# Expert-slot scatter-adds ordered per expert through four completion semaphores, with wider gathered rows

A Trainium2 kernel in raw Bass, reviewed for correctness before it was run.

## The reference

~~~python
import numpy as np
import jax
import jax.numpy as jnp
def _softmax(x, axis=-1):
    return jax.nn.softmax(x, axis=axis)
def _gelu(x):
    return jax.nn.gelu(x, approximate=True)
def _silu(x):
    return jax.nn.silu(x)
def _sigmoid(x):
    return jax.nn.sigmoid(x)
def _layernorm(x, axis=-1, eps=1e-05):
    m = jnp.mean(x, axis=axis, keepdims=True)
    v = jnp.var(x, axis=axis, keepdims=True)
    return (x - m) / jnp.sqrt(v + eps)
def _scatter_add(tgt, idx, src, axis=0):
    return tgt.at[idx].add(src)
def _segment_sum(src, seg, n):
    return jax.ops.segment_sum(src, seg, n)
kernel_name = 'mk_flamingo_gated_d1_seqx_r2_960585'
def setup_inputs(seed: int=0):
    np.random.seed(seed)
    _w = jnp.asarray
    def _rec_inputs():
        import jax
        import jax.numpy as jnp
        _rk = jax.random.key(seed)
        x = 0.0003765 + 1 * jax.random.normal(jax.random.fold_in(_rk, 1), (8, 512, 1024), jnp.float32)
        _lenS = 512 - jax.random.randint(jax.random.fold_in(_rk, 7), (8,), 0, max(1, 512 // 4) + 1, jnp.int32)
        _lenS2 = 512 - jax.random.randint(jax.random.fold_in(_rk, 8), (8,), 0, max(1, 512 // 4) + 1, jnp.int32)
        _ctx_2048P = jax.random.normal(jax.random.fold_in(_rk, 11), (8, 16, 1024), jnp.float32)
        _ctx_2048c = jax.random.dirichlet(jax.random.fold_in(_rk, 511), 0.3 * jnp.ones((16,), jnp.float32), (8, 512))
        _ctx_2048t = jnp.einsum('bsk,bkd->bsd', _ctx_2048c, _ctx_2048P)
        _ctx_2048t = _ctx_2048t * jax.lax.rsqrt(jnp.mean(jnp.square(_ctx_2048t)) + 1e-12) * 0.953939
        ctx_2048 = -0.000292821 + 1.00034 * (_ctx_2048t + 0.3 * jax.random.normal(jax.random.fold_in(_rk, 611), (8, 512, 1024), jnp.float32))
        _g = jax.random.normal(jax.random.fold_in(_rk, 9001), (2, 1), jnp.float32)
        _g = jnp.sign(_g) * jnp.maximum(jnp.abs(_g), 1.0) + (_g == 0) * 1.0
        g_xattn = _g[0]
        g_ffn = _g[1]
        return (x, ctx_2048, g_xattn, g_ffn)
    x, ctx_2048, g_xattn, g_ffn = _rec_inputs()
    def _L0_xattn_setup():
        import jax, jax.numpy as jnp
        import numpy as np
        key = jax.random.key(seed)
        k1, k2, k3, k4, k5 = jax.random.split(key, 5)
        B, D_MODEL, L = (2, 512, 1024)
        HEAD_DIM = 8
        H = D_MODEL // HEAD_DIM
        return {'k': jax.random.normal(k1, (B, D_MODEL, L), dtype=jnp.float32), 'v': jax.random.normal(k2, (B, D_MODEL, L), dtype=jnp.float32), 'q': jax.random.normal(k3, (B, D_MODEL, L), dtype=jnp.float32), 'ssm_kernel': jax.random.normal(k4, (H, L), dtype=jnp.float32), 'D': jax.random.normal(k5, (H,), dtype=jnp.float32), 'head_dim': HEAD_DIM}
    _L0_xattn_all = _L0_xattn_setup()
    _L0_xattn_in = {k: v for k, v in _L0_xattn_all.items() if k in ('ssm_kernel', 'D')}
    del _L0_xattn_all
    def _L0_ffn_setup():
        import jax, jax.numpy as jnp
        import numpy as np
        B, S, H = (4, 1024, 1024)
        E = 8
        F = H // E
        TOPK = 2
        LORA_R = 16
        LORA_SCALE = 1.0
        key = jax.random.key(seed)
        ks = jax.random.split(key, 7)
        x = jax.random.normal(ks[0], (B, S, H), dtype=jnp.float32)
        G = jax.random.normal(ks[1], (H, E), dtype=jnp.float32)
        gate_w = jax.random.normal(ks[2], (E, F, H), dtype=jnp.float32) * np.float32(np.sqrt(2.0 / H))
        up_w = jax.random.normal(ks[3], (E, F, H), dtype=jnp.float32) * np.float32(np.sqrt(2.0 / H))
        down_w = jax.random.normal(ks[4], (E, H, F), dtype=jnp.float32) * np.float32(np.sqrt(2.0 / F))
        lora_A = jax.random.normal(ks[5], (E, LORA_R, H), dtype=jnp.float32) * np.float32(np.sqrt(2.0 / H))
        lora_B = jax.random.normal(ks[6], (E, H, LORA_R), dtype=jnp.float32) * np.float32(np.sqrt(2.0 / LORA_R))
        return {'x': x, 'G': G, 'gate_w': gate_w, 'up_w': up_w, 'down_w': down_w, 'lora_A': lora_A, 'lora_B': lora_B}
    _L0_ffn_all = _L0_ffn_setup()
    _L0_ffn_in = {k: v for k, v in _L0_ffn_all.items() if k in ('G', 'gate_w', 'up_w', 'down_w', 'lora_A', 'lora_B')}
    del _L0_ffn_all
    return {'x': x, 'ctx_2048': ctx_2048, 'g_xattn': g_xattn, 'g_ffn': g_ffn, 'L0_xattn_ssm_kernel': _L0_xattn_in['ssm_kernel'], 'L0_xattn_D': _L0_xattn_in['D'], 'L0_ffn_G': _L0_ffn_in['G'], 'L0_ffn_gate_w': _L0_ffn_in['gate_w'], 'L0_ffn_up_w': _L0_ffn_in['up_w'], 'L0_ffn_down_w': _L0_ffn_in['down_w'], 'L0_ffn_lora_A': _L0_ffn_in['lora_A'], 'L0_ffn_lora_B': _L0_ffn_in['lora_B']}
def reference(x, ctx_2048, g_xattn, g_ffn, L0_xattn_ssm_kernel, L0_xattn_D, L0_ffn_G, L0_ffn_gate_w, L0_ffn_up_w, L0_ffn_down_w, L0_ffn_lora_A, L0_ffn_lora_B):
    import jax
    import jax.numpy as jnp
    def _L0_xattn_ref(k, v, q, ssm_kernel, D, head_dim):
        import jax, jax.numpy as jnp
        import numpy as np
        B, HD, L = k.shape
        H = HD // head_dim
        fft_size = 2 * L
        k_ = k.reshape(B, H, head_dim, L)
        v_ = v.reshape(B, H, head_dim, L)
        q_ = q.reshape(B, H, head_dim, L)
        kv = jnp.einsum('bhil,bhjl->bijhl', k_, v_)
        kv_f = jnp.fft.rfft(kv, n=fft_size)
        kernel_f = jnp.fft.rfft(ssm_kernel, n=fft_size)
        y = jnp.fft.irfft(kv_f * kernel_f, n=fft_size)[..., :L]
        out = y + kv * D[None, None, None, :, None]
        out = jnp.einsum('bijhl,bhil->bjhl', out, q_)
        out = jnp.transpose(out, (0, 2, 1, 3)).reshape(B, H * head_dim, L)
        return out.astype(k.dtype)
    def _L0_ffn_ref(x, G, gate_w, up_w, down_w, lora_A, lora_B):
        import jax, jax.numpy as jnp
        import numpy as np
        B, S, H = (4, 1024, 1024)
        E = 8
        F = H // E
        TOPK = 2
        LORA_R = 16
        LORA_SCALE = 1.0
        scores = jax.nn.softmax(jnp.einsum('bsh,he->bse', x, G), axis=-1)
        value, indices = jax.lax.top_k(scores, TOPK)
        onehot = jax.nn.one_hot(indices, E, dtype=value.dtype)
        w = jnp.einsum('bsk,bske->bse', value, onehot)
        gate = jax.nn.silu(jnp.einsum('bsh,efh->bsef', x, gate_w))
        up = jnp.einsum('bsh,efh->bsef', x, up_w)
        gated = gate * up
        out = jnp.einsum('bsef,bse,ehf->bsh', gated, w, down_w)
        lr = jnp.einsum('bsh,erh->bser', x, lora_A)
        out = out + LORA_SCALE * jnp.einsum('bser,bse,ehr->bsh', lr, w, lora_B)
        return out
    x = x + jnp.tanh(g_xattn[0]) * _L0_xattn_ref(ctx_2048, ctx_2048, _layernorm(x, axis=-1), L0_xattn_ssm_kernel, L0_xattn_D, 8)
    x = x + jnp.tanh(g_ffn[0]) * _L0_ffn_ref(_layernorm(x, axis=-1), L0_ffn_G, L0_ffn_gate_w, L0_ffn_up_w, L0_ffn_down_w, L0_ffn_lora_A, L0_ffn_lora_B)
    return x
_drawn_inputs = setup_inputs
def setup_inputs(seed=0):
    import zlib
    import numpy as np
    out = dict(_drawn_inputs(seed))
    spreads = {}
    factors = {}
    for name, (base, spread) in spreads.items():
        noise = np.random.default_rng([zlib.crc32(name.encode()), seed]).standard_normal(out[name].shape)
        drawn = base * np.exp(spread * noise) if base else spread * noise
        out[name] = jnp.asarray(drawn.astype(out[name].dtype))
    for name, factor in factors.items():
        out[name] = (out[name] * factor).astype(out[name].dtype)
    return out
~~~

## The kernel before

This version passed the check below.

Parts that the change does not touch are left out, as marked.

~~~python
from contextlib import ExitStack
import concourse.bass as bass
from concourse import mybir
F32 = mybir.dt.float32
F32R = mybir.dt.float32r
ALU = mybir.AluOpType
ACT = mybir.ActivationFunctionType
AX = mybir.AxisListType
P = 128
B, CH, L = 8, 512, 1024
HD = 8
NH = CH // HD
HT = 2
CT = HT * HD
NT = CH // CT
NC = L // P
IB = HD * B
WR = IB + IB // 2
ND = 4
YC = ND * IB + IB // 2
FULL = ND * IB
SK = IB + B
ZS = ND + 1
ZC = ZS * 2 * IB
KW = L + P
KS = KW - 3 * P
TW, SW = 6 * P, 5 * P
NP = NC // 2
ORDER = (1, 2, 3, 0)
EPS = 1e-5
HALF = 512
E, F, R = 8, 128, 16
ST = 32
KF = 2 * F + R
WC = NC * KF + L
WQ = E * WC // NT
BQ = R * L // P * E // NT
WT = WQ + BQ
TOKENS = NT * P
GT = 4
LANDED = 32 * NT // E + 48
SLOTS = 2 * TOKENS // P + E - 1
SG = SLOTS + 1
RW = L + E
NB = 4
BACK = SLOTS // NB
def view(ap, dims, shift=0):
    return bass.AP(tensor=ap.tensor, offset=ap.offset + shift, ap=[list(ap.ap[0])] + [list(d) for d in dims])
class Constants:
    def __init__(self, nc, ctx, g_xattn, g_ffn, ident, order, utri, ones, iota, grid, number):
        sb = lambda n, s: ctx.enter_context(nc.sbuf_tensor("const_" + n, s, F32))
        self.g_xattn, self.g_ffn = sb("g_xattn", [P, 1]), sb("g_ffn", [P, 1])
        self.ident, self.utri, self.ones = sb("ident", [P, P]), sb("utri", [P, P]), sb("ones", [P, P])
        self.order = sb("order", [P, E])
        self.iota = sb("iota", [P, P])
        self.grid = sb("grid", [P, SG])
        self.number = sb("number", [P, NT + 1])
        self.first = [(self.ident, ident), (self.g_xattn, g_xattn)]
        self.later = [(self.g_ffn, g_ffn), (self.order, order), (self.utri, utri), (self.ones, ones), (self.iota, iota),
                      (self.grid, grid), (self.number, number)]
def attend(nc, logits, constants, x_d, c_d, k_d, dskip_d, ag_d, w_d, khi_d, klo_d, kshi_d, kslo_d, out_d, normed_d, whi_d, wlo_d):
    ctx = ExitStack()
    with ctx:
        sb = lambda n, s, dt=F32: ctx.enter_context(nc.sbuf_tensor(n, s, dt))
        sem = lambda n: ctx.enter_context(nc.semaphore(n))
# ... lines 66 to 96 left out
        dcol = sb("dcol", [NH, 1])
        gt = sb("gt", [P, 1])
        epsc = sb("epsc", [P, 1])
        sum1 = sb("sum1", [P, 1])
# ... lines 101 to 111 left out
        Y = [ctx.enter_context(nc.psum_tensor(f"Y{s}", [P, 2, HALF], F32)) for s in range(2)]
        OP = ctx.enter_context(nc.psum_tensor("OP", [P, L], F32))
        XP = ctx.enter_context(nc.psum_tensor("XP", [P, L], F32))
# ... lines 115 to 160 left out
        with nc.Block() as block:
            @block.sync
            def _(eng):
# ... lines 164 to 190 left out
                def body(i, p, first=False, last=False):
# ... lines 192 to 203 left out
                    if not first:
                        eng.wait_ge(n2_done, i)
                        eng.dma_start(normed_d[i - 1, :, 0:L], n2[1 - p][:]).then_inc(n2_out[1 - p], 16)
                    eng.wait_ge(wlo_done, i + 1)
                    if not last:
# ... lines 209 to 223 left out
                eng.wait_ge(n2_done, NT)
                eng.dma_start(normed_d[NT - 1, :, 0:L], n2[1][:]).then_inc(n2_out[1], 16)
                for p in range(2):
                    eng.wait_ge(x_out[p], 16 * (NT // 2))
# ... lines 228 to 231 left out
            def _(eng):
                def products(i, h, half, p, have):
# ... lines 234 to 245 left out
                    nc.gpsimd.tensor_tensor(kv[:, c0:c0 + NC // 2, FULL:YC],
                                            cT[p][:, h, c0:c0 + NC // 2, 0:IB // 2],
                                            cT[p][:, h, c0:c0 + NC // 2, IB // 2:IB], ALU.mult).then_inc(kv_done, 1)
                def difference(n):
                    eng.wait_ge(square_done, 2 * n + 1)
                    if not (isinstance(n, int) and n < 1):
                        eng.wait_ge(diffhi_done, n)
                    nc.gpsimd.tensor_tensor(diff[:], kv[:, 0:2, :], kv[:, 2:4, :], ALU.subtract).then_inc(diff_done, 1)
                def low_kv(n, h):
                    for half in range(2):
# ... lines 256 to 264 left out
                def low_w(i):
                    eng.wait_ge(whi_done, i + 1)
                    nc.gpsimd.tensor_tensor(w_lo[:], w_raw[:], w_hi[:].bitcast(F32), ALU.subtract).then_inc(wlo_done, 1)
                def head(i, p, h, have):
                    products(i, h, 0, p, have)
# ... lines 270 to 289 left out
            def _(eng):
# ... lines 291 to 381 left out
                eng.wait_ge(const_in, 48)
                nc.scalar.activation(gt[:], gate[:], ACT.Tanh).then_inc(gate_ready, 1)
                nc.scalar.copy(ag_parts[:, :, 0, :], ag[:]).then_inc(ag_split, 1)
                root(0, 0, 16)
# ... lines 386 to 421 left out
            def _(eng):
                def multiply(i, p, h, n):
# ... lines 424 to 431 left out
                    if n in (1, 2):
                        eng.wait_ge(common_done, 2 * i + h + 1)
                        nc.vector.tensor_tensor(y, y, common[h][:], (ALU.add, ALU.subtract)[n - 1]).then_inc(joined, 1)
                        eng.wait_ge(joined, 4 * i + 2 * h + n)
                    q = qT[p][:, h, 2 * r:2 * r + 2, :]
# ... lines 437 to 443 left out
                    nc.vector.tensor_tensor(view(zz, [[ZC, 2], [IB, 2], [2, IB // 2]], (ND - 1) * 2 * IB + 1),
                                            view(y, [[HALF, 2], [0, 2], [1, IB // 2]], FULL),
                                            view(q, [[WR, 2], [IB // 2, 2], [1, IB // 2]], IB // 2),
                                            ALU.mult).then_inc(z_done, 1)
                def total(i, p, h, n):
                    s, r = n % 2, ORDER[n]
# ... lines 450 to 452 left out
                    nc.vector.tensor_reduce(oT[p][:, 2 * r:2 * r + 2, h * IB:(h + 1) * IB],
                                            view(z[s][:], [[ZC, 2], [2, IB], [2 * IB, ZS], [1, 2]]), AX.XY,
                                            ALU.add).then_inc(sum_done, 1)
                def invert(i):
                    eng.wait_ge(sd_done, 5 * i + 4)
                    nc.vector.reciprocal(rs[:], sd[:]).then_inc(st_done, 1)
                def residual(i, p):
                    eng.wait_ge(o_ready, i + 1)
# ... lines 461 to 464 left out
                    nc.vector.scalar_tensor_tensor(out=x_new[p][:], in0=OP[:], scalar=gt[:, 0:1],
                                                   in1=x_nat[p][:], op0=ALU.mult,
                                                   op1=ALU.add, accum_out=sum2[:]).then_inc(res_done, 1)
                def invert2(i):
                    eng.wait_ge(n2sd_done, 4 * i + 3)
                    nc.vector.reciprocal(rs2[:], sd2[:]).then_inc(n2st_done, 1)
                def low_n2(i):
                    eng.wait_ge(n2hi_done, i + 1)
                    nc.vector.tensor_tensor(n2_lo[:], XP[:].rearrange("p (c n) -> p c n", c=NC), n2_hi[:].bitcast(F32),
                                            ALU.subtract).then_inc(n2lo_done, 1)
                def take_lr(i):
# ... lines 476 to 478 left out
                    eng.wait_ge(small_done, i + 1)
                    nc.vector.tensor_tensor(to, XP[:, 0:E], p_small[:], ALU.add).then_inc(lr_done, 1)
                nc.vector.memset(epsc[:], EPS)
                eng.wait_ge(k_in, 32)
                nc.vector.tensor_tensor(krow[:, P - 1:P], krow[:, P - 1:P], dcol[:], ALU.add).then_inc(k_sum, 1)
                nc.vector.tensor_tensor(ksum, krow[:, P:P + KS], krow[:, 3 * P:3 * P + KS], ALU.add).then_inc(ks_sum, 1)
                eng.wait_ge(khi_done, 1)
                nc.vector.tensor_tensor(krow_lo, krow, krow_hi.bitcast(F32), ALU.subtract).then_inc(klo_done, 1)
                eng.wait_ge(kshi_done, 1)
                nc.vector.tensor_tensor(ksum_lo, ksum, ksum_hi.bitcast(F32), ALU.subtract).then_inc(kslo_done, 1)
                eng.wait_ge(klo_done, 1)
                eng.wait_ge(kslo_done, 1)
                nc.vector.memset(z[0][:], 0.0)
                nc.vector.memset(z[1][:], 0.0).then_inc(z_zero, 1)
                eng.wait_ge(z_zero, 1)
                invert(0)
                eng.wait_ge(gate_ready, 1)
                eng.wait_ge(ag_split, 1)
                nc.vector.tensor_tensor(ag_parts[:, :, 1, :], ag[:], ag_parts[:, :, 0, :].bitcast(F32), ALU.subtract).then_inc(ag_split, 1)
                def body(i, p, k, first=False, last=False):
                    if not first:
# ... lines 500 to 640 left out
                transpose_o(NT - 1, 1)
                project(NT - 2)
                transpose_n2(NT - 1, 1)
                project(NT - 1)
class Chosen:
    def __init__(self, nc, ctx):
        sb = lambda n, s, dt=F32: ctx.enter_context(nc.sbuf_tensor(n, s, dt))
        U32 = mybir.dt.uint32
        self.token, self.dest = sb("token", [P, SG], U32), sb("dest", [P, SG], U32)
        self.own = sb("own", [P, SG, E])
        self.table = sb("table", [P, 2, SG], mybir.dt.int32)
        self.ends = sb("ends", [P, E], mybir.dt.int32)
class Weights:
    def __init__(self, nc, ctx):
        sb = lambda n, s, dt=F32: ctx.enter_context(nc.sbuf_tensor(n, s, dt))
        self.hi = sb("wt_hi", [P, 2, WC], F32R)
        self.lo = sb("wt_lo", [P, 2, WC], F32R)
        self.lb = ctx.enter_context(nc.sbuf_tensor("lora_b", [P, 2, L], F32R))
        self.landed = ctx.enter_context(nc.semaphore("weights_landed"))
        self.lb_zero = ctx.enter_context(nc.semaphore("lb_zero"))
        self.packed = ctx.enter_context(nc.semaphore("packed"))
# ... lines 662 to 678 left out
class Rows:
    def __init__(self, nc, ctx):
        self.buffer = [ctx.enter_context(nc.sbuf_tensor(f"slot_rows{p}", [P, RW], F32)) for p in range(NB)]
        self.landed = [ctx.enter_context(nc.semaphore(f"rows_landed{p}")) for p in range(NB)]
    def gather(self, eng, keep, normed_d, k):
        eng.indirect_dma_start(out=self.buffer[k % NB][:], out_offset=None, in_=normed_d,
                               in_offset=bass.IndirectOffsetOnAxis(ap=keep.token[:, k:k + 1], axis=0)) \
            .then_inc(self.landed[k % NB], 16)
def route_tokens(nc, keep, weights, rows, logits, constants, normed_d, whi_d, wlo_d, bhi_d, blo_d, weight_d, spare_d):
    ctx = ExitStack()
    with ctx:
        sb = lambda n, s, dt=F32: ctx.enter_context(nc.sbuf_tensor(n, s, dt))
        sem = lambda n: ctx.enter_context(nc.semaphore(n))
        ps = lambda n, s: ctx.enter_context(nc.psum_tensor(n, s, F32))
        I32 = mybir.dt.int32
        ident, utri, ones = constants.ident, constants.utri, constants.ones
        utri_r, ones_r = sb("utri_r", [P, P], F32R), sb("ones_r", [P, P], F32R)
        order, iota, grid, number = constants.order, constants.iota, constants.grid, constants.number
        gate, gt = constants.g_ffn, sb("gt2", [P, 1])
        sc, ta, tb = sb("sc", [P, NT, E]), sb("ta", [P, NT, E]), sb("tb", [P, NT, E])
        wt = sb("wt", [P, NT, E])
        oh = [sb(f"oh{c}", [P, NT, E]) for c in range(2)]
        chosen = sb("chosen", [P, NT, E], F32R)
        sums = sb("sums", [P, E], F32R)
        col, top = sb("col", [P, NT]), [sb(f"top{c}", [P, NT]) for c in range(2)]
        nt, cum = sb("nt", [P, E]), sb("cum", [P, E + 1])
        nti = sb("nti", [P, E], I32)
        place, slot_i, row_i = sb("place", [P, 2, NT]), sb("slot_i", [P, 2, NT], I32), sb("row_i", [P, 2, NT], I32)
        slot_f, row_f = sb("slot_f", [P, 2, NT]), sb("row_f", [P, 2, NT])
        is_row = sb("is_row", [P, 2, NT, P], F32R)
        is_slot = sb("is_slot", [P, 2, NT, SG])
        groups = sb("groups", [P, NT // GT, E], F32R)
        slot_number = sb("slot_number", [P, 2, NT, SG], F32R)
        ended = sb("ended", [P, SG, E])
        expert, spare = sb("expert", [P, SG]), sb("spare", [P, SG])
        CNT, IDX = ps("CNT", [P, HALF]), ps("IDX", [P, HALF])
        TOT = CNT[:, NT * E:(NT + 1) * E]
        misc = sem("misc")
        rt = sem("rt")
        ex_done = sem("ex_done")
        cnt_done = sem("cnt_done")
        num_done = sem("num_done")
        token_done = sem("token_done")
        idx_done = sem("idx_done")
        weight_out, spare_out = sem("weight_out"), sem("spare_out")
        at = {}
        with nc.Block() as block:
            @block.vector
            def _(eng):
                n = [0]
                V = nc.vector
                def link(ins, name=None):
                    n[0] += 1
                    at[name] = n[0]
                    ins.then_inc(rt, 1)
                    eng.wait_ge(rt, n[0])
                def step(ins, name):
                    n[0] += 1
                    at[name] = n[0]
                    ins.then_inc(rt, 1)
                def tokens(c):
                    return c.rearrange("p (t o) -> p t o", o=1).to_broadcast([P, NT, E])
                def experts(c):
                    return c.rearrange("p (o e) -> p o e", o=1).to_broadcast([P, NT, E])
                V.memset(weights.lb[:].bitcast(F32), 0.0).then_inc(weights.lb_zero, 1)
                lg = logits[:]
                link(V.tensor_reduce(col[:], lg, AX.X, ALU.max))
                link(V.tensor_tensor(sc[:], lg, tokens(col[:]), ALU.subtract), "logits")
                eng.wait_ge(ex_done, 1)
                link(V.tensor_reduce(col[:], sc[:], AX.X, ALU.add))
                link(V.reciprocal(col[:], col[:]))
                link(V.tensor_tensor(sc[:], sc[:], tokens(col[:]), ALU.mult))
                for c, left in enumerate((sc, ta)):
                    link(V.tensor_reduce(top[c][:], left[:], AX.X, ALU.max))
                    link(V.tensor_tensor(tb[:], left[:], tokens(top[c][:]), ALU.is_equal))
                    link(V.tensor_tensor(tb[:], tb[:], experts(order[:]), ALU.mult))
                    link(V.tensor_reduce(col[:], tb[:], AX.X, ALU.max))
                    link(V.tensor_tensor(oh[c][:], tb[:], tokens(col[:]), ALU.is_equal))
                    if c == 0:
                        link(V.scalar_tensor_tensor(out=ta[:], in0=oh[0][:], scalar=-2.0, in1=sc[:],
                                                    op0=ALU.mult, op1=ALU.add))
                link(V.tensor_tensor(chosen[:], oh[0][:], oh[1][:], ALU.add))
                with nc.allow_low_precision("counts up to 32 are exact"):
                    link(V.tensor_reduce(groups[:], chosen[:].bitcast(F32).rearrange("p (g t) e -> p g e t", t=GT), AX.X, ALU.add))
                    link(V.tensor_reduce(sums[:], groups[:].bitcast(F32).rearrange("p g e -> p e g"), AX.X, ALU.add), "chosen")
                eng.wait_ge(misc, 3)
                link(V.scalar_tensor_tensor(out=wt[:], in0=chosen[:].bitcast(F32), scalar=gt[:, 0:1], in1=sc[:],
                                            op0=ALU.mult, op1=ALU.mult), "weights")
                link(V.memset(cum[:], 0.0))
                eng.wait_ge(cnt_done, 1)
                link(V.tensor_scalar(nti[:], TOT, float(P - 1), float(P), ALU.add, ALU.max))
                link(V.tensor_scalar(nti[:], nti[:], P.bit_length() - 1, None, ALU.logical_shift_right))
                link(V.tensor_copy(nt[:], nti[:]))
                for e in range(E):
                    link(V.tensor_tensor(cum[:, e + 1:e + 2], cum[:, e:e + 1], nt[:, e:e + 1], ALU.add))
                start, end = cum[:, 0:E], cum[:, 1:E + 1]
                link(V.tensor_scalar(nt[:], start, float(P), None, ALU.mult))
                link(V.tensor_tensor(sc[:], CNT[:, 0:NT * E].rearrange("p (t e) -> p t e", t=NT), experts(nt[:]), ALU.add))
                for c in range(2):
                    link(V.tensor_tensor(tb[:], oh[c][:], sc[:], ALU.mult))
                    link(V.tensor_reduce(place[:, c, :], tb[:], AX.X, ALU.add))
                link(V.tensor_copy(slot_i[:], place[:]))
                V.tensor_scalar(row_i[:], slot_i[:], P - 1, None, ALU.bitwise_and)
                link(V.tensor_scalar(slot_i[:], slot_i[:], P.bit_length() - 1, None, ALU.logical_shift_right))
                V.tensor_copy(row_f[:], row_i[:])
                link(V.tensor_copy(slot_f[:], slot_i[:]))
                for c in range(2):
                    step(V.tensor_tensor(is_slot[:, c], slot_f[:, c, :].rearrange("p (t o) -> p t o", o=1).to_broadcast([P, NT, SG]),
                                         grid[:].rearrange("p (o s) -> p o s", o=1).to_broadcast([P, NT, SG]), ALU.is_equal),
                         "slot%d" % c)
                    for half in range(2):
                        part = slice(half * NT // 2, (half + 1) * NT // 2)
                        step(V.tensor_tensor(is_row[:, c, part],
                                             row_f[:, c, part].rearrange("p (t o) -> p t o", o=1).to_broadcast([P, NT // 2, P]),
                                             iota[:].rearrange("p (o n) -> p o n", o=1).to_broadcast([P, NT // 2, P]),
                                             ALU.is_equal), "row%d%d" % (c, half))
                link(V.tensor_tensor(ended[:], grid[:].rearrange("p (s o) -> p s o", o=1).to_broadcast([P, SG, E]),
                                     end.rearrange("p (o e) -> p o e", o=1).to_broadcast([P, SG, E]), ALU.is_ge))
                link(V.tensor_reduce(expert[:], ended[:], AX.X, ALU.add))
                link(V.tensor_scalar(expert[:], expert[:], float(E - 1), None, ALU.min))
                link(V.tensor_copy(keep.table[:, 0, :], expert[:]))
                link(V.tensor_scalar(keep.table[:, 1, :], keep.table[:, 0, :], 1, None, ALU.bitwise_and))
                V.tensor_copy(keep.ends[:], end)
                V.tensor_tensor(keep.own[:], expert[:].rearrange("p (s o) -> p s o", o=1).to_broadcast([P, SG, E]),
                                iota[:, 0:E].rearrange("p (o e) -> p o e", o=1).to_broadcast([P, SG, E]), ALU.is_equal)
                eng.wait_ge(idx_done, 1)
                V.tensor_scalar(keep.token[:], IDX[:, 0:SG], -1.0, 0.0, ALU.add, ALU.max).then_inc(token_done, 1)
                link(V.tensor_scalar(spare[:], IDX[:, 0:SG], 0.0, number[:, NT:NT + 1], ALU.is_equal, ALU.mult))
                V.scalar_tensor_tensor(out=keep.dest[:], in0=IDX[:, 0:SG], scalar=-1.0, in1=spare[:], op0=ALU.add, op1=ALU.add)
            @block.sync
            def _(eng):
                eng.wait_ge(weights.lb_zero, 1)
                eng.dma_start(spare_d, normed_d[0:P, 0:L]).then_inc(spare_out, 16)
                for e in range(2):
                    weights.load(eng, whi_d, wlo_d, e)
                eng.wait_ge(rt, at["weights"])
                eng.dma_start(weight_d, wt[:]).then_inc(weight_out, 16)
                for e in range(2):
                    weights.pack(eng, whi_d, bhi_d, e)
# ... lines 818 to 827 left out
            @block.scalar
            def _(eng):
                eng.wait_ge(rt, at["logits"])
                nc.scalar.activation(sc[:], sc[:], ACT.Exp).then_inc(ex_done, 1)
                nc.scalar.copy(utri_r[:], utri[:]).then_inc(misc, 1)
                nc.scalar.copy(ones_r[:], ones[:]).then_inc(misc, 1)
                nc.scalar.activation(gt[:], gate[:], ACT.Tanh).then_inc(misc, 1)
            @block.gpsimd
            def _(eng):
                for c in range(2):
                    eng.wait_ge(rt, at["slot%d" % c])
                    for half in range(2):
                        part = slice(half * NT // 2, (half + 1) * NT // 2)
                        nc.gpsimd.tensor_tensor(slot_number[:, c, part], is_slot[:, c, part],
                                                number[:, part].rearrange("p (t o) -> p t o", o=1).to_broadcast([P, NT // 2, SG]),
                                                ALU.mult).then_inc(num_done, 1)
                eng.wait_ge(weight_out, 16)
                eng.wait_ge(token_done, 1)
                for k in range(NB):
                    rows.gather(eng, keep, normed_d, k)
            @block.tensor
            def _(eng):
                eng.wait_ge(misc, 3)
                eng.wait_ge(rt, at["chosen"])
                flat = chosen[:].rearrange("p t e -> p (t e)")
                nc.tensor.matmul(CNT[:, 0:NT * E], utri_r[:], flat, start=True, stop=False)
                grouped = CNT[:, 0:NT * E].rearrange("p (g t e) -> p g t e", t=GT, e=E)
                by_group = chosen[:].rearrange("p (g t) e -> p g t e", t=GT)
                for s in range(1, GT):
                    nc.tensor.matmul(grouped[:, :, s:GT, :], ones_r[:], by_group[:, :, 0:GT - s, :], start=False, stop=False)
                for s in range(1, NT // GT):
                    nc.tensor.matmul(grouped[:, s:NT // GT], ones_r[:],
                                     groups[:, 0:NT // GT - s, :].rearrange("p g (o e) -> p g o e", o=1)
                                     .to_broadcast([P, NT // GT - s, GT, E]), start=False, stop=s == NT // GT - 1)
                nc.tensor.matmul(TOT, ones_r[:], sums[:], start=True, stop=True).then_inc(cnt_done, 1)
                for c in range(2):
                    for half in range(2):
                        eng.wait_ge(num_done, 2 * c + half + 1)
                        eng.wait_ge(rt, at["row%d%d" % (c, half)])
                        for t in range(half * NT // 2, (half + 1) * NT // 2):
                            mm = nc.tensor.matmul(IDX[:, 0:SG], is_row[:, c, t, :], slot_number[:, c, t, :],
                                                  start=c == 0 and t == 0, stop=c == 1 and t == NT - 1)
                mm.then_inc(idx_done, 1)
def experts_on_slots(nc, keep, constants, weights, rows, whi_d, wlo_d, bhi_d, blo_d, normed_d, rows_d):
    ctx = ExitStack()
    with ctx:
        sb = lambda n, s, dt=F32: ctx.enter_context(nc.sbuf_tensor(n, s, dt))
        sem = lambda n: ctx.enter_context(nc.semaphore(n))
        ps = lambda n, s: ctx.enter_context(nc.psum_tensor(n, s, F32))
        ident = constants.ident
        xr, xr_in = rows.buffer, rows.landed
        xt_hi = [sb(f"xu_hi{p}", [P, NC, P], F32R) for p in range(2)]
        xt_lo = [sb(f"xu_lo{p}", [P, NC, P], F32R) for p in range(2)]
        h = [sb(f"h{p}", [P, 2 * F]) for p in range(2)]
        ht_hi = [sb(f"ht_hi{p}", [P, 2 * P], F32R) for p in range(2)]
        ht_lo = [sb(f"ht_lo{p}", [P, P], F32R) for p in range(2)]
        made = [sb(f"made{p}", [P, L]) for p in range(NB)]
        wrow = [sb(f"wrow{p}", [P, 1]) for p in range(NB)]
        own_weight = [sb(f"own_weight{p}", [P, E]) for p in range(NB)]
        XT = ps("XU", [P, L])
        GU = [ps(f"GU{p}", [P, HALF]) for p in range(2)]
        HT = ps("HT", [P, HALF])
        D = [ps(f"DD{c}", [P, HALF]) for c in range(2)]
        xt_ready, xhi_done, xlo_done = sem("xt_ready3"), sem("xhi_done3"), sem("xlo_done3")
        gu_ready = sem("gu_ready")
        h_zero, lr_done = sem("h_zero"), sem("lr_done3")
        silu_done, h_done = sem("silu_done"), sem("h_done")
        ht_ready, hhi_done, hlo_done = sem("ht_ready"), sem("hhi_done"), sem("hlo_done")
        d_ready = sem("d_ready")
        d_out = [sem(f"d_out{c}") for c in range(2)]
        wrow_done = sem("wrow_done")
        scattered = sem("scattered")
        def table(kind, k):
            return keep.table[0:1, kind, bass.ds(k, 1)]
        with nc.Block() as block:
            @block.sync
            def _(eng):
                eng.wait_ge(weights.packed, 32 * E)
                for x in range(2, E):
                    eng.wait_ge(d_ready, eng.value_load(keep.ends[0:1, x - 2:x - 1], min_val=1, max_val=SLOTS))
                    weights.load_b(eng, bhi_d, blo_d, x)
                    weights.load(eng, whi_d, wlo_d, x, singly=True)
            @block.gpsimd
            def _(eng):
                def scatter(k):
                    eng.wait_ge(d_out[0], k + 1)
                    eng.wait_ge(d_out[1], k + 1)
                    if k:
                        eng.wait_ge(scattered, 16 * k)
                    eng.indirect_dma_start(out=rows_d,
                                           out_offset=bass.IndirectOffsetOnAxis(ap=keep.dest[:, k:k + 1], axis=0),
                                           in_=made[k % NB][:], in_offset=None, compute_op=ALU.add).then_inc(scattered, 16)
                for k in range(SLOTS):
                    if k + NB < SLOTS:
                        eng.wait_ge(xt_ready, k + 1)
                        eng.wait_ge(wrow_done, k + 1)
                        rows.gather(eng, keep, normed_d, k + NB)
                    if k:
                        scatter(k - 1)
                scatter(SLOTS - 1)
                eng.wait_ge(scattered, 16 * SLOTS)
            @block.scalar
            def _(eng):
                def high(k, p):
                    eng.wait_ge(xt_ready, k + 1)
                    if not (isinstance(k, int) and k < 2):
                        eng.wait_ge(gu_ready, k - 1)
                    nc.scalar.copy(xt_hi[p][:], XT[:].rearrange("p (c n) -> p c n", c=NC)).then_inc(xhi_done, 1)
                def slot(k, q, first=False, last=False):
                    p = q % 2
# ... lines 938 to 944 left out
                    nc.scalar.activation(h[p][:, 0:F], GU[p][:, 0:F], ACT.Silu).then_inc(silu_done, 1)
                    if not first:
                        copy_out(k - 1, (q - 1) % NB)
                    eng.wait_ge(ht_ready, k + 1)
                    nc.scalar.copy(ht_hi[p][:], HT[:, 0:2 * P]).then_inc(hhi_done, 1)
                def copy_out(k, q):
                    eng.wait_ge(d_ready, k + 1)
                    eng.wait_ge(wrow_done, k + 1)
                    if not (isinstance(k, int) and k < NB):
                        eng.wait_ge(scattered, 16 * (k - NB + 1))
                    nc.scalar.mul(made[q][:, 0:HALF], D[0][:], wrow[q][:, 0:1]).then_inc(d_out[0], 1)
                high(0, 0)
                eng.wait_ge(h_zero, 1)
                slot(0, 0, first=True)
                for q in range(1, NB):
                    slot(q, q)
                with eng.Fori(1, BACK) as j:
                    for q in range(NB):
                        slot(NB * j + q, q)
                for k in range(NB * BACK, SLOTS):
                    slot(k, k % NB, last=k == SLOTS - 1)
                copy_out(SLOTS - 1, (SLOTS - 1) % NB)
            @block.vector
            def _(eng):
                def row_weight(k, q):
                    eng.wait_ge(xr_in[q], 4 * (k - q) + 16)
                    if not (isinstance(k, int) and k < NB):
                        eng.wait_ge(d_out[0], k - NB + 1)
                        eng.wait_ge(d_out[1], k - NB + 1)
                        eng.wait_ge(wrow_done, k - NB + 1)
                    at = slice(k, k + 1) if isinstance(k, int) else bass.ds(k, 1)
                    nc.vector.scalar_tensor_tensor(out=own_weight[q][:], in0=xr[q][:, L:RW], scalar=1.0,
                                                   in1=keep.own[:, at, :].rearrange("p o e -> p (o e)"), op0=ALU.mult,
                                                   op1=ALU.mult, accum_out=wrow[q][:]).then_inc(wrow_done, 1)
                def lows(k, p):
                    eng.wait_ge(xhi_done, k + 1)
                    nc.vector.tensor_tensor(xt_lo[p][:], XT[:].rearrange("p (c n) -> p c n", c=NC),
                                            xt_hi[p][:].bitcast(F32), ALU.subtract).then_inc(xlo_done, 1)
                def copy_out(k, q):
                    eng.wait_ge(d_ready, k + 1)
                    eng.wait_ge(wrow_done, k + 1)
                    if not (isinstance(k, int) and k < NB):
                        eng.wait_ge(scattered, 16 * (k - NB + 1))
                    nc.vector.tensor_scalar(made[q][:, HALF:L], D[1][:], wrow[q][:, 0:1], None, ALU.mult).then_inc(d_out[1], 1)
                def slot(k, q, first=False, last=False):
                    p = q % 2
                    if not last:
                        lows(k + 1, 1 - p)
                    row_weight(k, q)
                    eng.wait_ge(silu_done, k + 1)
                    nc.vector.tensor_tensor(h[p][:, 0:F], GU[p][:, F:2 * F], h[p][:, 0:F], ALU.mult).then_inc(h_done, 1)
                    if not first:
                        copy_out(k - 1, (q - 1) % NB)
                    eng.wait_ge(hhi_done, k + 1)
                    nc.vector.tensor_tensor(ht_lo[p][:], HT[:, 0:P], ht_hi[p][:, 0:P].bitcast(F32), ALU.subtract)
                    nc.vector.tensor_tensor(ht_hi[p][ST:2 * ST, P:2 * P], HT[ST:2 * ST, P:2 * P],
                                            ht_hi[p][ST:2 * ST, P:2 * P].bitcast(F32), ALU.subtract).then_inc(hlo_done, 1)
                for p in range(2):
                    last = nc.vector.memset(h[p][:, F:2 * F], 0.0)
                last.then_inc(h_zero, 1)
                lows(0, 0)
                slot(0, 0, first=True)
                for q in range(1, NB):
                    slot(q, q)
                with eng.Fori(1, BACK) as j:
                    for q in range(NB):
                        slot(NB * j + q, q)
                for k in range(NB * BACK, SLOTS):
                    slot(k, k % NB, last=k == SLOTS - 1)
                copy_out(SLOTS - 1, (SLOTS - 1) % NB)
            @block.tensor
            def _(eng):
                def transposes(k, q):
# ... lines 1018 to 1020 left out
                    for c in range(NC):
                        mm = nc.tensor.transpose(XT[:, c * P:(c + 1) * P], xr[q][:, c * P:(c + 1) * P], ident[:])
                    mm.then_inc(xt_ready, 1)
                def first_product(k, p, odd):
# ... lines 1025 to 1063 left out
                def read_table(k, p):
                    eng.reg_load(loaded, table(0, k))
                    eng.reg_alu(expert[p], loaded, 0, ALU.max)
                    eng.reg_load(parity[p], table(1, k))
                def finish(k, p):
                    second_product(k, p, eng.snap(parity[p], min_val=0, max_val=1))
                def slot(k, q, first=False, last=False):
                    p = q % 2
                    if not last:
                        transposes(k + 1, (q + 1) % NB)
                    e = eng.snap(expert[p], min_val=0, max_val=E - 1)
                    odd = eng.snap(parity[p], min_val=0, max_val=1)
                    eng.wait_ge(weights.landed, LANDED * e + LANDED)
                    first_product(k, p, odd)
# ... lines 1078 to 1085 left out
                for q in range(1, NB):
                    slot(q, q)
                with eng.Fori(1, BACK) as j:
                    for q in range(NB):
                        slot(NB * j + q, q)
# ... lines 1091 to 1093 left out
def build(nc, x, c, k, dskip, g1, g2, ident, ag, w, order, utri, ones, iota, grid, number, out):
    dram = lambda n, s: nc.dram_tensor(n, s, F32).ap()
# ... lines 1096 to 1100 left out
    with ExitStack() as ctx:
        logits = ctx.enter_context(nc.sbuf_tensor("logits", [P, NT, E], F32))
# ... lines 1103 to 1110 left out
def kernel(**inputs):
# ... lines 1112 to 1143 left out
    ins = [nc.dram_tensor("in_" + n, v.shape, mybir.dt.from_np(v.dtype), kind="ExternalInput").ap() for n, v in arrays.items()]
    out = nc.dram_tensor("out", (NT + 1, P, L), F32, kind="ExternalOutput").ap()
# ... lines 1146 to 1150 left out
~~~

## The change

The scatter-adds of finished expert slots used to run one after another, each waiting for the one before. Slots of one expert never hold the same token, so the counts that a scatter waits for on the completion semaphores now cover only the scatters of earlier experts; fully empty trailing slots, which all hit the spare rows, still wait for every earlier one. The routing stage computes a table `keep.need` with the required count for each of four semaphores, and the GpSimd queue loads these counts into registers. Rows of `normed_d` also grow from `L + E` to `L + 2 * E` columns, with the extra columns zeroed.

~~~diff
--- before.py
+++ after.py
@@ -40,9 +40,9 @@
 GT = 4
 LANDED = 32 * NT // E + 48
 SLOTS = 2 * TOKENS // P + E - 1
 SG = SLOTS + 1
-RW = L + E
+RW = L + 2 * E
 NB = 4
 BACK = SLOTS // NB
 def view(ap, dims, shift=0):
     return bass.AP(tensor=ap.tensor, offset=ap.offset + shift, ap=[list(ap.ap[0])] + [list(d) for d in dims])
@@ -646,8 +646,11 @@
     def __init__(self, nc, ctx):
         sb = lambda n, s, dt=F32: ctx.enter_context(nc.sbuf_tensor(n, s, dt))
         U32 = mybir.dt.uint32
         self.token, self.dest = sb("token", [P, SG], U32), sb("dest", [P, SG], U32)
+        self.need = sb("need", [P, NB, SG], mybir.dt.int32)
+        self.opened = sb("opened", [1, NB, E])
+        self.scattered = [ctx.enter_context(nc.semaphore(f"scattered{b}")) for b in range(NB)]
         self.own = sb("own", [P, SG, E])
         self.table = sb("table", [P, 2, SG], mybir.dt.int32)
         self.ends = sb("ends", [P, E], mybir.dt.int32)
 class Weights:
@@ -695,9 +698,9 @@
         utri_r, ones_r = sb("utri_r", [P, P], F32R), sb("ones_r", [P, P], F32R)
         order, iota, grid, number = constants.order, constants.iota, constants.grid, constants.number
         gate, gt = constants.g_ffn, sb("gt2", [P, 1])
         sc, ta, tb = sb("sc", [P, NT, E]), sb("ta", [P, NT, E]), sb("tb", [P, NT, E])
-        wt = sb("wt", [P, NT, E])
+        wt = sb("wt", [P, NT, 2 * E])
         oh = [sb(f"oh{c}", [P, NT, E]) for c in range(2)]
         chosen = sb("chosen", [P, NT, E], F32R)
         sums = sb("sums", [P, E], F32R)
         col, top = sb("col", [P, NT]), [sb(f"top{c}", [P, NT]) for c in range(2)]
@@ -710,8 +713,10 @@
         groups = sb("groups", [P, NT // GT, E], F32R)
         slot_number = sb("slot_number", [P, 2, NT, SG], F32R)
         ended = sb("ended", [P, SG, E])
         expert, spare = sb("expert", [P, SG]), sb("spare", [P, SG])
+        began, last, shift = sb("began", [P, SG]), sb("last", [P, SG]), sb("shift", [P, NB, SG])
+        need_i = sb("need_i", [P, NB, SG], I32)
         CNT, IDX = ps("CNT", [P, HALF]), ps("IDX", [P, HALF])
         TOT = CNT[:, NT * E:(NT + 1) * E]
         misc = sem("misc")
         rt = sem("rt")
@@ -740,8 +745,11 @@
                     return c.rearrange("p (t o) -> p t o", o=1).to_broadcast([P, NT, E])
                 def experts(c):
                     return c.rearrange("p (o e) -> p o e", o=1).to_broadcast([P, NT, E])
                 V.memset(weights.lb[:].bitcast(F32), 0.0).then_inc(weights.lb_zero, 1)
+                link(V.memset(wt[:], 0.0))
+                for b in range(NB):
+                    link(V.memset(shift[:, b, :], float(NB - 1 - b)))
                 lg = logits[:]
                 link(V.tensor_reduce(col[:], lg, AX.X, ALU.max))
                 link(V.tensor_tensor(sc[:], lg, tokens(col[:]), ALU.subtract), "logits")
                 eng.wait_ge(ex_done, 1)
@@ -761,9 +769,9 @@
                 with nc.allow_low_precision("counts up to 32 are exact"):
                     link(V.tensor_reduce(groups[:], chosen[:].bitcast(F32).rearrange("p (g t) e -> p g e t", t=GT), AX.X, ALU.add))
                     link(V.tensor_reduce(sums[:], groups[:].bitcast(F32).rearrange("p g e -> p e g"), AX.X, ALU.add), "chosen")
                 eng.wait_ge(misc, 3)
-                link(V.scalar_tensor_tensor(out=wt[:], in0=chosen[:].bitcast(F32), scalar=gt[:, 0:1], in1=sc[:],
+                link(V.scalar_tensor_tensor(out=wt[:, :, 0:E], in0=chosen[:].bitcast(F32), scalar=gt[:, 0:1], in1=sc[:],
                                             op0=ALU.mult, op1=ALU.mult), "weights")
                 link(V.memset(cum[:], 0.0))
                 eng.wait_ge(cnt_done, 1)
                 link(V.tensor_scalar(nti[:], TOT, float(P - 1), float(P), ALU.add, ALU.max))
@@ -800,8 +808,16 @@
                 link(V.tensor_scalar(keep.table[:, 1, :], keep.table[:, 0, :], 1, None, ALU.bitwise_and))
                 V.tensor_copy(keep.ends[:], end)
                 V.tensor_tensor(keep.own[:], expert[:].rearrange("p (s o) -> p s o", o=1).to_broadcast([P, SG, E]),
                                 iota[:, 0:E].rearrange("p (o e) -> p o e", o=1).to_broadcast([P, SG, E]), ALU.is_equal)
+                link(V.tensor_tensor(last[:], ended[:, :, E - 1:E].rearrange("p s o -> p (s o)"), grid[:], ALU.mult))
+                link(V.tensor_tensor(ended[:], ended[:], end.rearrange("p (o e) -> p o e", o=1).to_broadcast([P, SG, E]), ALU.mult))
+                link(V.tensor_reduce(began[:], ended[:], AX.X, ALU.max))
+                link(V.tensor_tensor(began[:], began[:], last[:], ALU.max))
+                link(V.tensor_tensor(need_i[:], shift[:], began[:].rearrange("p (o s) -> p o s", o=1).to_broadcast([P, NB, SG]),
+                                     ALU.add))
+                link(V.tensor_scalar(need_i[:], need_i[:], NB.bit_length() - 1, None, ALU.logical_shift_right))
+                V.tensor_scalar(keep.need[:], need_i[:], 16.0, 16.0, ALU.mult, ALU.add)
                 eng.wait_ge(idx_done, 1)
                 V.tensor_scalar(keep.token[:], IDX[:, 0:SG], -1.0, 0.0, ALU.add, ALU.max).then_inc(token_done, 1)
                 link(V.tensor_scalar(spare[:], IDX[:, 0:SG], 0.0, number[:, NT:NT + 1], ALU.is_equal, ALU.mult))
                 V.scalar_tensor_tensor(out=keep.dest[:], in0=IDX[:, 0:SG], scalar=-1.0, in1=spare[:], op0=ALU.add, op1=ALU.add)
@@ -833,16 +849,20 @@
                 nc.scalar.copy(ones_r[:], ones[:]).then_inc(misc, 1)
                 nc.scalar.activation(gt[:], gate[:], ACT.Tanh).then_inc(misc, 1)
             @block.gpsimd
             def _(eng):
+                for b in range(NB):
+                    eng.dma_start(keep.opened[0:1, b, :], normed_d[0:1, 0:E]).then_inc(keep.scattered[b], 16)
                 for c in range(2):
                     eng.wait_ge(rt, at["slot%d" % c])
                     for half in range(2):
                         part = slice(half * NT // 2, (half + 1) * NT // 2)
                         nc.gpsimd.tensor_tensor(slot_number[:, c, part], is_slot[:, c, part],
                                                 number[:, part].rearrange("p (t o) -> p t o", o=1).to_broadcast([P, NT // 2, SG]),
                                                 ALU.mult).then_inc(num_done, 1)
                 eng.wait_ge(weight_out, 16)
+                for b in range(NB):
+                    eng.wait_ge(keep.scattered[b], 16)
                 eng.wait_ge(token_done, 1)
                 for k in range(NB):
                     rows.gather(eng, keep, normed_d, k)
             @block.tensor
@@ -895,9 +915,10 @@
         ht_ready, hhi_done, hlo_done = sem("ht_ready"), sem("hhi_done"), sem("hlo_done")
         d_ready = sem("d_ready")
         d_out = [sem(f"d_out{c}") for c in range(2)]
         wrow_done = sem("wrow_done")
-        scattered = sem("scattered")
+        scattered = keep.scattered
+        clear = [sb(f"clear{b}", [P, 1]) for b in range(NB)]
         def table(kind, k):
             return keep.table[0:1, kind, bass.ds(k, 1)]
         with nc.Block() as block:
             @block.sync
@@ -909,24 +930,27 @@
                     weights.load(eng, whi_d, wlo_d, x, singly=True)
             @block.gpsimd
             def _(eng):
                 def scatter(k):
+                    need = [eng.value_load(keep.need[0:1, b, k:k + 1], min_val=1, max_val=16 * (BACK + 2)) for b in range(NB)]
+                    for b in range(NB):
+                        eng.wait_ge(scattered[b], need[b])
+                        nc.gpsimd.tensor_tensor(clear[b][:], keep.own[:, 0, 0:1], keep.own[:, 0, 0:1], ALU.mult)
                     eng.wait_ge(d_out[0], k + 1)
                     eng.wait_ge(d_out[1], k + 1)
-                    if k:
-                        eng.wait_ge(scattered, 16 * k)
                     eng.indirect_dma_start(out=rows_d,
                                            out_offset=bass.IndirectOffsetOnAxis(ap=keep.dest[:, k:k + 1], axis=0),
-                                           in_=made[k % NB][:], in_offset=None, compute_op=ALU.add).then_inc(scattered, 16)
+                                           in_=made[k % NB][:], in_offset=None, compute_op=ALU.add).then_inc(scattered[k % NB], 16)
                 for k in range(SLOTS):
                     if k + NB < SLOTS:
                         eng.wait_ge(xt_ready, k + 1)
                         eng.wait_ge(wrow_done, k + 1)
                         rows.gather(eng, keep, normed_d, k + NB)
                     if k:
                         scatter(k - 1)
                 scatter(SLOTS - 1)
-                eng.wait_ge(scattered, 16 * SLOTS)
+                for b in range(NB):
+                    eng.wait_ge(scattered[b], 16 * ((SLOTS - 1 - b) // NB + 2))
             @block.scalar
             def _(eng):
                 def high(k, p):
                     eng.wait_ge(xt_ready, k + 1)
@@ -950,9 +974,9 @@
                 def copy_out(k, q):
                     eng.wait_ge(d_ready, k + 1)
                     eng.wait_ge(wrow_done, k + 1)
                     if not (isinstance(k, int) and k < NB):
-                        eng.wait_ge(scattered, 16 * (k - NB + 1))
+                        eng.wait_ge(scattered[q], 4 * (k - q) + 16)
                     nc.scalar.mul(made[q][:, 0:HALF], D[0][:], wrow[q][:, 0:1]).then_inc(d_out[0], 1)
                 high(0, 0)
                 eng.wait_ge(h_zero, 1)
                 slot(0, 0, first=True)
@@ -972,9 +996,9 @@
                         eng.wait_ge(d_out[0], k - NB + 1)
                         eng.wait_ge(d_out[1], k - NB + 1)
                         eng.wait_ge(wrow_done, k - NB + 1)
                     at = slice(k, k + 1) if isinstance(k, int) else bass.ds(k, 1)
-                    nc.vector.scalar_tensor_tensor(out=own_weight[q][:], in0=xr[q][:, L:RW], scalar=1.0,
+                    nc.vector.scalar_tensor_tensor(out=own_weight[q][:], in0=xr[q][:, L:L + E], scalar=1.0,
                                                    in1=keep.own[:, at, :].rearrange("p o e -> p (o e)"), op0=ALU.mult,
                                                    op1=ALU.mult, accum_out=wrow[q][:]).then_inc(wrow_done, 1)
                 def lows(k, p):
                     eng.wait_ge(xhi_done, k + 1)
@@ -983,9 +1007,9 @@
                 def copy_out(k, q):
                     eng.wait_ge(d_ready, k + 1)
                     eng.wait_ge(wrow_done, k + 1)
                     if not (isinstance(k, int) and k < NB):
-                        eng.wait_ge(scattered, 16 * (k - NB + 1))
+                        eng.wait_ge(scattered[q], 4 * (k - q) + 16)
                     nc.vector.tensor_scalar(made[q][:, HALF:L], D[1][:], wrow[q][:, 0:1], None, ALU.mult).then_inc(d_out[1], 1)
                 def slot(k, q, first=False, last=False):
                     p = q % 2
                     if not last:
~~~

## The check

The check is the build for the chip, then a run in the instruction-level simulator with its race detector on. The run must end, and the outputs must be finite and agree with the reference within bounds. The ways it can end:

A. it passes
B. a data race: two accesses to the same memory (SBUF, PSUM or DRAM) that nothing orders, a PSUM bank conflict among them
C. a semaphore race: a wait that different increments can meet, or an increment or clear that is not ordered with a wait and can change what the wait sees
D. deadlock or hang: instructions wait on each other for ever, whether the build finds the cycle, the simulator stops, or the run times out
E. NaN or inf turns up in an output or on the way
F. wrong values: finite, but they differ from the reference by more than the check allows
G. a read of memory that was never written or still holds another tile's data, or an access out of bounds
H. the build refuses the kernel: no space, an operand or instruction that the hardware rules do not allow, or a check of the builder such as low-precision accumulation
I. the chip stops the program with an error

## The review, before the run

Sizes: NT = 32, TOKENS = 4096, SLOTS = 71, SG = 72, NB = 4, BACK = 17.

**Ordering on `rows_d`.** For slot s, `began` is the largest `end` not above s, which is the first slot of its expert. Where `ended[..., E-1]` is set, `last` makes it s itself. The count of earlier slots in class b is `(began + 3 - b) >> 2`. For began = 1, b = 0 this gives 1; for began = 3, b = 3 it gives 0; for began = 4, b = 3 it gives 1. All are right.

`keep.need` multiplies by 16 and adds 16 for the opening DMA. Its largest value is (73 >> 2)·16 + 16 = 304, equal to `16 * (BACK + 2)`. Within one expert only its last slot has spare rows, so unordered scatters touch disjoint rows. Tokens shared between experts, and reused spare rows, stay ordered.

**Shared semaphores.** Scatters k and k+4 increment the same `scattered[b]`. `scatter(k+4)` waits for both `d_out` counts at k+5. Both `copy_out` routines first wait `scattered[q] >= 4 * (k - q) + 16`. For k = 4j + q that is 16j + 16: the opening plus j scatters, up to k-4. So at most one scatter per semaphore is in flight, and no wait can be met by mixed increments.

In the loop at j = 1, q = 0, `copy_out(3, 3)` waits for 16, which the opening DMA supplied. The tail call `copy_out(70, 2)` waits for 288, which is 17 scatters plus the opening. The final waits are 304 for b = 0..2 and 288 for b = 3, matching 18 and 17 slots. The opening increments are awaited on GpSimd before the first gather.

**Reuse of `made`.** The same `copy_out` wait proves that scatter k-4 has finished reading. Scalar and vector both have it.

**Deadlock.** Every needed scatter was issued earlier on the same queue, and `began <= k`. No new cycle appears.

**Wider rows.** `wt` is zeroed in full, then columns 0:E are written, so the gathered tail is initialised. `row_weight` reads `L:L + E`. The destination `weight_d` lies in omitted lines and must span `L:RW`; the unchanged code suggests it does. The opening DMAs read columns 0:E, disjoint from the weight columns being written.

**Index arithmetic.** All values are small integers, exact in fp32. The shift by `NB.bit_length() - 1` is 2. Each dependent Vector step goes through `link`. `keep.need` is written without a link, but it is read only in the next Block, as `keep.dest` already was.

**Space.** The additions are a few KiB per partition, and the visible routing tensors total roughly 165 KiB. That fits the roughly 208 KiB usable in the Trainium skill's "SBUF — State Buffer" page.

**Doubtful places.**
- Scatters of one expert now overlap on `rows_d`. This is clean only if the race detector resolves an indirect destination to the rows actually named. If it takes the whole tensor, the first pair is a race. The care taken over spare rows fits row-exact checking.
- `clear[b]` is rewritten on every scatter by GpSimd with no completion semaphore. Nothing reads it, and each partition is rewritten by the same core. The passing version already has an unsynchronised same-engine write after read (`row_i` from `slot_i`, then `slot_i`) and repeated PE writes to `IDX`. It has no equivalent GpSimd write after write.
- 71 × 4 = 284 `value_load` calls on one engine need register reuse. The PE code already snaps many values in unrolled slots, and only four are live here at once.
- `ended[:, :, E - 1:E].rearrange("p s o -> p (s o)")` merges a strided dimension with one of size 1, which the builder must accept.

The least trusted place is the concurrent `indirect_dma_start` into `rows_d`, then the unsynchronised `clear` writes. The counts and arithmetic close.

A 0.60, B 0.19, C 0.05, D 0.03, E 0.01, F 0.02, G 0.02, H 0.07, I 0.01

Forecast: A

## The result

The version failed with a data race.

~~~text
RaceCondition: Single-core race (core 0)
WRITE(clear0) without proper synchronization with prior op WRITE(clear0) which is Pool instruction #564, but this WRITE is only synchronized with Pool instructions through #561.
Prior Instruction I-4039 :  PL TensorTensor wait:S[scattered0]>=R[Pool_tmp_load_need_4002] out=[dt.float32@clear0_set:[[1, 128], [1, 1]]] in=[dt.float32@own_set:[[576, 128], [1, 1]], dt.float32@own_set:[[576, 128], [1, 1]]] op=AluOpType.mult 
Current Instruction I-4093 :  PL TensorTensor wait:S[scattered0]>=R[Pool_tmp_load_need_4056] out=[dt.float32@clear0_set:[[1, 128], [1, 1]]] in=[dt.float32@own_set:[[576, 128], [1, 1]], dt.float32@own_set:[[576, 128], [1, 1]]] op=AluOpType.mult 
~~~

## The repair

A later version passed the same check. Against the failing version:

~~~diff
--- before.py
+++ after.py
@@ -911,36 +911,36 @@
         xt_ready, xhi_done, xlo_done = sem("xt_ready3"), sem("xhi_done3"), sem("xlo_done3")
         gu_ready = sem("gu_ready")
         h_zero, lr_done = sem("h_zero"), sem("lr_done3")
         silu_done, h_done = sem("silu_done"), sem("h_done")
         ht_ready, hhi_done, hlo_done = sem("ht_ready"), sem("hhi_done"), sem("hlo_done")
         d_ready = sem("d_ready")
         d_out = [sem(f"d_out{c}") for c in range(2)]
         wrow_done = sem("wrow_done")
         scattered = keep.scattered
-        clear = [sb(f"clear{b}", [P, 1]) for b in range(NB)]
+        clear = sb("clear", [1, SLOTS * NB])
         def table(kind, k):
             return keep.table[0:1, kind, bass.ds(k, 1)]
         with nc.Block() as block:
             @block.sync
             def _(eng):
                 eng.wait_ge(weights.packed, 32 * E)
                 for x in range(2, E):
                     eng.wait_ge(d_ready, eng.value_load(keep.ends[0:1, x - 2:x - 1], min_val=1, max_val=SLOTS))
                     weights.load_b(eng, bhi_d, blo_d, x)
                     weights.load(eng, whi_d, wlo_d, x, singly=True)
             @block.gpsimd
             def _(eng):
                 def scatter(k):
                     need = [eng.value_load(keep.need[0:1, b, k:k + 1], min_val=1, max_val=16 * (BACK + 2)) for b in range(NB)]
                     for b in range(NB):
                         eng.wait_ge(scattered[b], need[b])
-                        nc.gpsimd.tensor_tensor(clear[b][:], keep.own[:, 0, 0:1], keep.own[:, 0, 0:1], ALU.mult)
+                        nc.gpsimd.tensor_tensor(clear[:, NB * k + b:NB * k + b + 1], keep.own[0:1, k, 0:1], keep.own[0:1, k, 0:1], ALU.mult)
                     eng.wait_ge(d_out[0], k + 1)
                     eng.wait_ge(d_out[1], k + 1)
                     eng.indirect_dma_start(out=rows_d,
                                            out_offset=bass.IndirectOffsetOnAxis(ap=keep.dest[:, k:k + 1], axis=0),
                                            in_=made[k % NB][:], in_offset=None, compute_op=ALU.add).then_inc(scattered[k % NB], 16)
                 for k in range(SLOTS):
                     if k + NB < SLOTS:
                         eng.wait_ge(xt_ready, k + 1)
                         eng.wait_ge(wrow_done, k + 1)
~~~

## Which parts matter

Each of these was run through the same check:

- only the part of the repair at lines 920 to 920 (from `clear = [sb(f"clear{b}", [P, 1]) for b in range(NB)]`) of the failing version: was refused by the build ("AssertionError: tensor_tensor partition size mismatch: AP[0] has 284 partitions, AP[1] has 128 partitions /   line 1133, in build: experts_on_slots(nc, keep, constants, weights, rows, whi, wlo, bhi, blo, normed, /   line 931, in experts_on_slots: @block.gpsimd")

## Why

The fault is in `scatter(k)` on the GpSimd queue, in the line under each of the four waits:

`nc.gpsimd.tensor_tensor(clear[b][:], keep.own[:, 0, 0:1], keep.own[:, 0, 0:1], ALU.mult)`

`clear` holds four tensors of shape `[P, 1]`, one per `b`. `scatter` is traced for k = 0 to 70, so each `clear[b]` is written 71 times at the same bytes. No write carries a `then_inc`, and no wait refers to an earlier `clear` write.

The tool reports that pattern. Both printed instructions are `PL TensorTensor` with `out=[dt.float32@clear0_set:[[1, 128], [1, 1]]]`, so they are two writes of all of `clear[0]` from two calls of `scatter`. Each carries its wait on `scattered0` against a loaded register.

The earlier write is Pool instruction #564. The later one "is only synchronized with Pool instructions through #561". The detector does not count program order on the Pool queue as ordering between these writes. It counts what waits and drains have proved, and that proof stops three instructions short.

The waits in `scatter` do order other things. `eng.wait_ge(scattered[b], need[b])` is met by DMA completions, and the `d_out` waits by Scalar and Vector work. Such chains can lead back to an earlier gather that the Pool queue issued. None of them is raised by a `clear` write.

The repair replaces the four tensors with `clear = sb("clear", [1, SLOTS * NB])`, which is 284 columns on one partition. Each write goes to column `NB * k + b`. The largest is 4·70 + 3 = 283, and no two pairs (k, b) share a column. Every element is therefore written once, and no conflicting pair remains in that tensor.

This is a full cure for that memory, reached by giving up reuse. It adds no semaphore and changes no order.

The repair's two lines belong together. The declaration alone was refused by the build, because the old indexing then gives 284 partitions against 128. That run says nothing about the race. The instruction line alone was not run; it would index a Python list with a tuple. The partition slice `0:1` on `keep.own` matches the one-partition output. Reading slot `k` instead of slot 0 has no part in removing the conflict, since nothing in the code shown writes `keep.own` in this Block.

The counts in `keep.need`, the split `scattered` semaphores, the wider rows and the overlapping accumulates into `rows_d` are the same in the version that passed. They did not cause this failure.

The printed message leaves three things open. It does not name what supplied the order through #561, or which calls of `scatter` the two instructions belong to. It says nothing of how the detector treats indirect destinations in `rows_d`, though the later version passed with those accumulates unchanged.

## On a chip

This write pair would probably do no harm on a chip: both writes store the same product of unchanged inputs, and nothing in the code shown reads `clear`. The Trainium skill's "GPSIMD Engine Reference" page says a core starts the next Pool instruction once its own share of the last is done, and each core keeps its own 16 partitions, so the same core rewrites the same partitions. This rests on that page and the code; no chip run is shown.

## The review in hindsight

The review found the exact place and then talked itself out of it: "`clear[b]` is rewritten on every scatter by GpSimd with no completion semaphore. Nothing reads it, and each partition is rewritten by the same core."

Both halves of that defence concern harm on the chip. The check asks whether anything orders two accesses to the same memory, and a write after a write needs no reader to count. The review's forecast leaned on program order on one engine satisfying the detector.

It also looked for precedent and wrote "It has no equivalent GpSimd write after write." That left the assumption unsupported, yet B received only 0.19. The precedents it cited were a write after a read on Vector and PE writes to `IDX`, which are a different hazard and a different engine.

The code pointed the other way. In `row_weight`, the Vector queue waits on its own semaphore, `eng.wait_ge(wrow_done, k - NB + 1)`, before it rewrites `own_weight[q]` and `wrow[q]`. In the routing stage, `link` increments `rt` and waits for it even between two Vector instructions. The `clear` writes had no such guard.

It named the concurrent `indirect_dma_start` into `rows_d` as least trusted, ahead of `clear`. That code is unchanged in the version that passed.

## What to carry to other kernels

When a change adds a scratch output to a repeated instruction, treat that output as a buffer with reuse: find the wait or the explicit drain that proves the previous write finished, even on the same engine (repeated PE matmul writes such as those to `IDX` aside) and even if nobody reads it. A wait placed before the instruction orders it behind what raised that semaphore and what that was itself ordered after; check whether the engine's own last write lies on that chain. If the scratch is tiny, one element per use removes the pair, as the passing repair did.
